# A change to a kernel

A Trainium2 kernel in Tile for eight cores. Each change is traced through the code before it is run; then its result is given, and at the end why.

## The inputs

From the reference program:

~~~python
kernel_name = 'mk_vit_tower_postln_d1_tok_img768_r4_d61e68'
~~~

The reference program's inputs, by name, type and shape, before any split over the cores:

~~~text
x: bfloat16 [64, 224, 224, 3]
L0_tok_W: bfloat16 [192, 768]
L0_tok_b: bfloat16 [192]
L0_tok_cls_token: bfloat16 [1, 1, 192]
L0_tok_pos_embed: bfloat16 [1, 197, 192]
L0_attn_w_in: bfloat16 [768, 192]
L0_attn_w_conv: bfloat16 [384, 1, 4]
L0_attn_w_xproj: bfloat16 [33, 384]
L0_attn_w_dt: bfloat16 [384, 1]
L0_attn_b_dt: bfloat16 [384]
L0_attn_a_log: bfloat16 [384, 16]
L0_attn_d_param: bfloat16 [384]
L0_attn_w_out: bfloat16 [192, 384]
L0_ffn_W_qkv: bfloat16 [576, 192]
L0_ffn_b_qkv: bfloat16 [576]
L0_ffn_W_gate: bfloat16 [8, 192]
L0_ffn_b_gate: bfloat16 [8]
L0_ffn_A: bfloat16 [8, 16, 192]
L0_ffn_B_lora: bfloat16 [8, 576, 16]
L0_ffn_W_proj: bfloat16 [192, 192]
L0_ffn_b_proj: bfloat16 [192]
~~~

## The kernel

This version passes the check below. Parts that the changes do not touch are left out, as marked.

~~~python
from concourse import mybir
BF = mybir.dt.bfloat16
F32 = mybir.dt.float32
F16 = mybir.dt.float16
F32R = mybir.dt.float32r
AL = mybir.AluOpType
AF = mybir.ActivationFunctionType
AX = mybir.AxisListType
NIMG = 8
T = 197
TP = 198
KA, KB = 116, 82
SHIFT = 24.0
QS = (0, 98)
KW = (98, 99)
def input_shard_spec():
    return {"x": (("core_a", "core_b", "hbm"), None, None, None)}
def kernel(tc, ins, outs):
    nc = tc.nc
    out = outs[0]
    mm, tr = nc.tensor.matmul, nc.tensor.transpose
    V, S, G = nc.vector, nc.scalar, nc.gpsimd
    from contextlib import ExitStack
    with ExitStack() as st:
        cp = st.enter_context(tc.sbuf_pool(name="cp", bufs=1))
        wk = st.enter_context(tc.sbuf_pool(name="wk", bufs=2))
        w4 = st.enter_context(tc.sbuf_pool(name="w4", bufs=4))
        pu = st.enter_context(tc.psum_pool(name="pu", bufs=2))
        py = st.enter_context(tc.psum_pool(name="py", bufs=1))
        pm = st.enter_context(tc.psum_pool(name="pm", bufs=3))
        ld_cm = tc.sbuf_pool(name="ld", bufs=1)
        ld = ld_cm.__enter__()
        def psf(p, n):
            t = pm.tile([128, 512], F32, name="mm", tag="mm")
            return t[:p, :n]
        def psb(p, n):
            t = pm.tile([128, 1024], BF, name="mb", tag="mm")
            return t[:p, :n]
        def psh(p, n):
            t = pm.tile([128, 1024], F16, name="mh", tag="mm")
            return t[:p, :n]
        x = ins["x"]
        xts = {}
        def load_x(b):
            for h in range(2):
                t = wk.tile([98, 768], BF, name="xt", tag="xt", bufs=4)
                src = x[b, h * 112:(h + 1) * 112, :, :].rearrange("(i r) (j w) c -> i j r (w c)", r=16, w=16)
                for i in range(7):
                    nc.sync.dma_start(out=t[i * 14:(i + 1) * 14, :].rearrange("p (r q) -> p r q", r=16), in_=src[i])
                xts[b, h] = t
        wtok = ld.tile([96, 2, 768], BF, name="wtok")
        nc.sync.dma_start(out=wtok[:], in_=ins["L0_tok_W"].rearrange("(m p) k -> p m k", p=96))
        load_x(0)
        pos = ld.tile([99, 2, 192], BF, name="pos")
        for h in range(2):
            nc.gpsimd.dma_start(out=pos[:, h, :], in_=ins["L0_tok_pos_embed"][0, QS[h]:QS[h] + 99, :])
# ... lines 57 to 66 left out
        wdt = cp.tile([33, 384], BF, name="wdt")
        nc.sync.dma_start(out=wdt[32:33, :], in_=ins["L0_attn_w_dt"].rearrange("d o -> o d"))
        bdt = cp.tile([128, 3], BF, name="bdt")
        nc.sync.dma_start(out=bdt[:], in_=ins["L0_attn_b_dt"].rearrange("(j p) -> p j", p=128))
        alog = ld.tile([128, 3, 16], BF, name="alog")
        nc.sync.dma_start(out=alog[:], in_=ins["L0_attn_a_log"].rearrange("(j p) n -> p j n", p=128))
        dpar = ld.tile([128, 3], BF, name="dpar")
        nc.sync.dma_start(out=dpar[:], in_=ins["L0_attn_d_param"].rearrange("(j p) -> p j", p=128))
        load_x(1)
        wout = ld.tile([96, 2, 384], BF, name="wout")
        nc.sync.dma_start(out=wout[:], in_=ins["L0_attn_w_out"].rearrange("(m p) k -> p m k", p=96))
        wqkv = ld.tile([96, 6, 192], BF, name="wqkv")
        nc.sync.dma_start(out=wqkv[:], in_=ins["L0_ffn_W_qkv"].rearrange("(m p) k -> p m k", p=96))
        wg = ld.tile([8, 192], BF, name="wg")
        nc.sync.dma_start(out=wg[:], in_=ins["L0_ffn_W_gate"][:, :])
        la = ld.tile([128, 192], BF, name="la")
        nc.sync.dma_start(out=la[:], in_=ins["L0_ffn_A"].rearrange("n r d -> (n r) d"))
        lb = ld.tile([96, 6, 8, 16], BF, name="lb")
        for j in range(6):
            nc.sync.dma_start(out=lb[:, j], in_=ins["L0_ffn_B_lora"][:, j * 96:(j + 1) * 96, :].rearrange("n p r -> p n r"))
        wpj = ld.tile([96, 2, 192], BF, name="wpj")
        nc.sync.dma_start(out=wpj[:], in_=ins["L0_ffn_W_proj"].rearrange("(m p) k -> p m k", p=96))
        ones = ld.tile([128, 128], BF, name="ones")
        V.memset(ones[:], 1.0)
        ident = cp.tile([128, 128], BF, name="ident")
        G.affine_select(out=ident[:], in_=ones[:], pattern=[[-1, 128]], compare_op=AL.is_equal, fill=0.0, base=0, channel_multiplier=1)
        identf = cp.tile([128, 128], F32, name="identf")
        V.tensor_copy(identf[:], ident[:])
        identh = cp.tile([128, 128], F16, name="identh")
        V.tensor_copy(identh[:], ident[:])
        identr = cp.tile([128, 128], F32R, name="identr")
        V.tensor_copy(identr[:], ident[:])
        mhalf = cp.tile([128, 2], F32, name="mhalf")
        V.memset(mhalf[:], -0.5)
        sht = cp.tile([128, 1], F32, name="sht")
        V.memset(sht[:], -SHIFT)
        wtr = ld.tile([96, 2, 768], BF, name="wtr")
        for m in range(2):
            eng = V if m == 0 else G
            eng.tensor_copy(wtr[:, m].rearrange("p (q c) -> p c q", c=3), wtok[:, m].rearrange("p (c q) -> p c q", c=3))
        wtT = cp.tile([128, 6, 192], BF, name="wtT")
        for g in range(2):
            ps = psb(128, 576)
            for kk in range(3):
                for m in range(2):
                    k = g * 3 + kk
                    tr(ps[:, kk * 192 + m * 96: kk * 192 + m * 96 + 96], wtr[:, m, k * 128:(k + 1) * 128], ident[:96, :96])
            S.copy(wtT[:, g * 3:(g + 1) * 3, :].rearrange("p a b -> p (a b)"), ps)
        posT = cp.tile([96, 2, T], F32, name="posT")
        ps = psb(96, 400).rearrange("p (m t) -> p m t", m=2)
        for m in range(2):
            for h in range(2):
                tr(ps[:, m, QS[h]:QS[h] + KW[h]], pos[:KW[h], h, m * 96:(m + 1) * 96], ident[:KW[h], :KW[h]])
        tokbf = cp.tile([96, 2], F32, name="tokbf")
        V.tensor_copy(tokbf[:], tokb[:])
        for m in range(2):
            V.tensor_scalar(posT[:, m, 1:], ps[:, m, 1:T], tokbf[:, m:m + 1], None, op0=AL.add)
            V.tensor_tensor(posT[:, m, 0:1], ps[:, m, 0:1], clsT[:, m:m + 1], op=AL.add)
        wcvf = ld.tile([128, 3, 4], F32, name="wcvf")
        V.tensor_copy(wcvf[:], wcv[:])
        dgC = cp.tile([128, 3, 4, 128], BF, name="dgC")
        for j in range(3):
            for k in range(4):
                G.tensor_scalar(dgC[:, j, k, :], ident[:], wcvf[:, j, k:k + 1], 0.5, op0=AL.mult, op1=AL.mult)
        wiT = cp.tile([96, 2, 768], BF, name="wiT")
        for m in range(2):
            ps = psb(96, 768)
            for j in range(6):
                tr(ps[:, j * 128:(j + 1) * 128], win[:, j, m * 96:(m + 1) * 96], ident[:])
            S.copy(wiT[:, m, 0:384], ps[:, 0:384])
            S.mul(wiT[:, m, 384:768], ps[:, 384:768], 0.5)
        wxf = cp.tile([128, 3, 80], F32, name="wxf")
        G.memset(wxf[:], 0.0)
        ps = psb(128, 108).rearrange("p (j k) -> p j k", j=3)
        for j in range(3):
            tr(ps[:, j, :33], wxp[:, j * 128:(j + 1) * 128], ident[:33, :33])
        V.tensor_copy(wxf[:, :, 32:33], ps[:, :, 0:1])
        V.tensor_copy(wxf[:, :, 0:16], ps[:, :, 1:17])
        V.tensor_copy(wxf[:, :, 64:80], ps[:, :, 17:33])
        amat = cp.tile([128, 3, 16], F32, name="amat")
        S.activation(amat[:], alog[:], AF.Exp)
        V.tensor_scalar(amat[:], amat[:], -1.0, None, op0=AL.mult)
        dparf = cp.tile([128, 3], F32, name="dparf")
        V.tensor_copy(dparf[:], dpar[:])
        dgD = cp.tile([128, 3, 128], F32, name="dgD")
# ... lines 152 to 158 stand in the diff
        for t in ab:
# ... lines 160 to 167 stand in the diff
                for m in range(2):
# ... lines 169 to 174 stand in the diff
            G.memset(wv[:], 0.0)
            G.memset(wv[96:97, 1, :, 16:17], 1.0)
            blq = cp.tile([128, 2, 12, 32], BF, name="blq")
            blv = cp.tile([128, 12, 17], BF, name="blv")
            G.memset(blq[:], 0.0)
            G.memset(blv[:], 0.0)
            bq = ins["L0_ffn_b_qkv"]
            for i in range(2):
                nc.sync.dma_start(out=wq[96:97, 1, i, :, 0:16], in_=bq[i * 192:(i + 1) * 192].rearrange("(o h c) -> o h c", o=1, c=16))
            nc.sync.dma_start(out=wv[96:97, 1, :, 0:16], in_=bq[384:576].rearrange("(o h c) -> o h c", o=1, c=16))
            for i in range(3):
                ps = psb(96, 384).rearrange("p (m k) -> p m k", m=2)
                for m in range(2):
                    for jj in range(2):
                        tr(ps[:, m, jj * 96:(jj + 1) * 96], wqkv[:, i * 2 + jj, m * 96:(m + 1) * 96], ident[:96, :96])
                src = ps.rearrange("p m (h c) -> p m h c", c=16)
                if i < 2:
                    for m in range(2):
                        S.copy(wq[:96, m, i, :, 0:16], src[:, m])
                else:
                    for m in range(2):
                        S.copy(wv[:96, m, :, 0:16], src[:, m])
                ps = psb(128, 192)
                for jj in range(2):
                    tr(ps[:, jj * 96:(jj + 1) * 96], lb[:, i * 2 + jj].rearrange("p n r -> p (n r)"), ident[:96, :96])
# ... lines 200 to 205 stand in the diff
            ps = psb(96, 272).rearrange("p (m k) -> p m k", m=2)
            for m in range(2):
# ... lines 208 to 213 stand in the diff
                for j in range(2):
                    tr(ps[:, m, j * 96:(j + 1) * 96], wpj[:, j, m * 96:(m + 1) * 96], ident[:96, :96])
            S.copy(wpT[:], ps)
            rI = cp.tile([97, 192], BF, name="rI")
            G.memset(rI[:96, 0:96], 0.0)
# ... lines 219 to 384 stand in the diff
            for m in range(2):
# ... lines 386 to 392 stand in the diff
            ps = psf(99, 384).rearrange("p (h e) -> p h e", h=2)
            for h in range(2):
                for j in range(3):
                    mm(ps[:, h, :], yz[:, j, bb, QS[h]:QS[h] + 99], W["woT"][:, j, :], start=(j == 0), stop=False)
# ... lines 397 to 407 stand in the diff
            yield
            ps = psf(99, 272).rearrange("p (h e) -> p h e", h=2)
            for h in range(2):
                for m in range(2):
                    kk = 96 + m
# ... lines 413 to 438 stand in the diff
            ps = psf(99, 408).rearrange("p (h e) -> p h e", h=2)
            for h in range(2):
                for m in range(2):
# ... lines 442 to 480 stand in the diff
                mm(ps[:, h, :], hT1[:97, 1, QS[h]:QS[h] + 99], W["rI"][:], start=True, stop=False)
# ... lines 482 to 547 stand in the diff
~~~

## The check

Each version is built for the chip and then run in the instruction-level simulator with its race detector on. The run must end, and the outputs must be finite and agree with the reference within bounds. A version can fail by a data race, a semaphore race, a deadlock, NaN or inf, wrong values, a read of memory that it has not written, or a refusal by the build. The simulator fills memory that was never written with NaN and refuses most reads of bytes that still belong to an earlier tile. Tile gives a tile its slot at its first write; tiles of one tag take their slots in the order in which the code first writes them, while other ready work may be reordered; a deadlock over slots is found when the kernel is built. The race detector takes semaphore waits and drains, with what follows from them, as order. Queue order serves between TensorE's matmuls and transposes, except in the row-tile case below; on another engine it does not order a compute instruction's write after an earlier compute instruction's read, whatever the distance. It also counts as data races, when nothing orders them, two engines on one PSUM bank and 32-partition quadrant, reads included; two matmuls from different row tiles of one tiling mode into one bank and quadrant; and two Pool instructions in which different Q7 cores both read or both write the same 16 partitions, the cores being counted from each operand's start partition. A wait on an engine's compute instruction covers its earlier compute instructions. Most reads of SBUF or PSUM bytes last written under another tensor's name are refused, padding included.

## Change 1, to the kernel above

~~~diff
--- before.py
+++ after.py
@@ -152,7 +152,7 @@
         for j in range(3):
             V.tensor_scalar(dgD[:, j, :], ident[:], dparf[:, j:j + 1], None, op0=AL.mult)
         xT = [cp.tile([128, 6, 2, T], BF, name=f"xT{p}") for p in range(1)]
-        ab = [cp.tile([128, 2, 8, TP], F32, name=f"ab{p}") for p in range(2)]
+        ab = [cp.tile([128, 2, 4, TP], F32, name=f"ab{p}") for p in range(3)]
         h1T = [cp.tile([97, 2, T], F16, name=f"h1T{p}") for p in range(3)]
         for t in xT:
             G.memset(t[:, :, :, 0:1], 0.0)
@@ -160,8 +160,8 @@
             G.memset(t[:, :, :, 0:1], 0.0)
         for t in h1T:
             G.memset(t[96:97], 1.0)
+        W = {}
         def late_setup():
-            W = {}
             woT = cp.tile([128, 3, 192], F32R, name="woT")
             ps = psb(128, 576).rearrange("p (j k) -> p j k", j=3)
             for j in range(3):
@@ -169,6 +169,7 @@
                     tr(ps[:, j, m * 96:(m + 1) * 96], wout[:, m, j * 128:(j + 1) * 128], ident[:96, :96])
             S.copy(woT[:], ps)
             W["woT"] = woT
+            yield
             wq = cp.tile([97, 2, 2, 12, 32], BF, name="wq")
             wv = cp.tile([97, 2, 12, 17], BF, name="wv")
             G.memset(wq[:], 0.0)
@@ -200,6 +201,7 @@
                 src = ps.rearrange("p (h c) -> p h c", c=16)
                 dst = blq[:, i, :, 0:16] if i < 2 else blv[:, :, 0:16]
                 S.mul(dst, src, 2.0)
+                yield
             wga = cp.tile([97, 2, 136], BF, name="wga")
             G.memset(wga[96:97], 0.0)
             nc.sync.dma_start(out=wga[96:97, 1, 0:8], in_=ins["L0_ffn_b_gate"].rearrange("(o n) -> o n", o=1))
@@ -208,6 +210,7 @@
                 tr(ps[:, m, 0:8], wg[:, m * 96:(m + 1) * 96], ident[:8, :8])
                 tr(ps[:, m, 8:136], la[:, m * 96:(m + 1) * 96], ident[:])
             S.copy(wga[:96], ps)
+            yield
             wpT = cp.tile([96, 2, 192], BF, name="wpT")
             ps = psb(96, 384).rearrange("p (m k) -> p m k", m=2)
             for m in range(2):
@@ -219,166 +222,243 @@
             G.tensor_copy(rI[:96, 96:192], ident[:96, :96])
             nc.sync.dma_start(out=rI[96:97, :], in_=ins["L0_ffn_b_proj"].rearrange("(o n) -> o n", o=1))
             W.update(wq=wq, wv=wv, blq=blq, blv=blv, wga=wga, wpT=wpT, rI=rI)
-            return W
-        def front(p, res):
-            xt_ = xT[0]
-            for bb in range(2):
-                for h in range(2):
-                    xt = xts[2 * p + bb, h]
-                    ps = psb(128, 588).rearrange("p (k t) -> p k t", k=6)
-                    for k in range(6):
-                        tr(ps[:, k, :], xt[:, k * 128:(k + 1) * 128], ident[:98, :98])
-                    dst = xt_[:, :, bb, 1 + h * 98:1 + h * 98 + 98]
-                    if h == 0:
-                        S.copy(dst, ps)
-                    else:
-                        V.tensor_copy(dst, ps)
-                    yield
+            yield
+        def fl(ap):
+            return ap.rearrange("p b t -> p (b t)")
+        def front(p, r):
+            halves = [(bb, h) for bb in range(2) for h in range(2)]
+            pend = None
+            for bb, h in halves:
+                xt = xts[2 * p + bb, h]
+                if pend is not None:
+                    pend()
+                ps = psb(128, 588).rearrange("p (k t) -> p k t", k=6)
+                for k in range(6):
+                    tr(ps[:, k, :], xt[:, k * 128:(k + 1) * 128], ident[:98, :98])
+                dst = xT[0][:, :, bb, 1 + h * 98:1 + h * 98 + 98]
+                pend = (lambda d=dst, q=ps: S.copy(d, q))
+                yield
+            pend()
+            if p < 3:
+                load_x(2 * p + 2)
+                load_x(2 * p + 3)
+            yield
             hh = wk.tile([96, 2, 2, TP], BF, name="hh", tag="hh", bufs=3)
             hl = wk.tile([96, 2, 2, TP], BF, name="hl", tag="hl", bufs=3)
             G.memset(hh[:, :, :, T:], 0.0)
             G.memset(hl[:, :, :, T:], 0.0)
-            for m in range(2):
+            r.update(hh=hh, hl=hl)
+            def embed(m):
                 ps = psf(96, 394)
                 for k in range(6):
-                    mm(ps, wtT[:, k, m * 96:(m + 1) * 96], xt_[:, k].rearrange("p b t -> p (b t)"), start=(k == 0), stop=(k == 5))
+                    mm(ps, wtT[:, k, m * 96:(m + 1) * 96], xT[0][:, k].rearrange("p b t -> p (b t)"), start=(k == 0), stop=(k == 5))
+                return ps
+            def hadd(m, ps):
                 hf = wk.tile([96, 2, T], F32, name="hf", tag="hf", bufs=1)
                 V.tensor_tensor(hf[:], ps.rearrange("p (b t) -> p b t", b=2), posT[:, m:m + 1, :].to_broadcast([96, 2, T]), op=AL.add)
-                G.tensor_copy(hh[:, m, :, 0:T], hf[:])
+                return hf
+            def hsplit(m, hf):
+                S.copy(hh[:, m, :, 0:T], hf[:])
                 G.tensor_tensor(hl[:, m, :, 0:T], hf[:], hh[:, m, :, 0:T], op=AL.subtract)
-                yield
-            res.update(hh=hh, hl=hl)
-            yield from mamba_in(p, hh, hl, res)
-        def fl(ap):
-            return ap.rearrange("p b t -> p (b t)")
+            e0 = embed(0)
+            yield
+            f0 = hadd(0, e0)
+            e1 = embed(1)
+            yield
+            hsplit(0, f0)
+            f1 = hadd(1, e1)
+            yield
+            hsplit(1, f1)
+            yield
+            yield from mamba_in(p, r)
+        def inproj(r, c):
+            ps = psf(128, 2 * TP)
+            i = 0
+            for m in range(2):
+                for t in (r["hh"], r["hl"]):
+                    mm(ps, wiT[:, m, c * 128:(c + 1) * 128], fl(t[:, m]), start=(i == 0), stop=(i == 3))
+                    i += 1
+            return ps
         def silu(dst, ps):
             th = wk.tile([128, 2 * TP], F32, name="th", tag="th", bufs=2)
             S.activation(th[:], ps, AF.Tanh)
             V.scalar_tensor_tensor(dst, th[:], 1.0, ps, op0=AL.add, op1=AL.mult)
-        def mamba_in(p, hh, hl, res):
-            r = dict(hh=hh, hl=hl)
-            xs = wk.tile([128, 3, 2, TP], F32, name="xs", tag="xs")
-            zs = wk.tile([128, 3, 2, TP], F32, name="zs", tag="zs")
-            def inproj(c):
-                ps = psf(128, 2 * TP)
-                i = 0
-                for m in range(2):
-                    for t in (hh, hl):
-                        mm(ps, wiT[:, m, c * 128:(c + 1) * 128], fl(t[:, m]), start=(i == 0), stop=(i == 3))
-                        i += 1
-                return ps
+        def zgate(r):
+            r["zs"] = [None] * 3
             for j in range(3):
+                ps = inproj(r, 3 + j)
+                yield
+                zs = wk.tile([128, 2, TP], F32, name="zs", tag="zs", bufs=3)
+                silu(fl(zs[:]), ps)
+                r["zs"][j] = zs
+                yield
+        def mamba_in(p, r):
+            xs = [wk.tile([128, 2, TP], F32, name="xs", tag="xs", bufs=5) for _ in range(3)]
+            x0 = [None] * 3
+            def split(j, ps):
                 x0h = wk.tile([128, 2, 3 + TP], BF, name="x0h", tag="x0h")
                 x0l = wk.tile([128, 2, 3 + TP], BF, name="x0l", tag="x0l")
                 G.memset(x0h[:, :, 0:3], 0.0)
                 G.memset(x0l[:, :, 0:3], 0.0)
-                ps = inproj(j)
                 pv = ps.rearrange("p (b t) -> p b t", b=2)
                 S.copy(x0h[:, :, 3:], pv)
                 V.tensor_tensor(x0l[:, :, 3:], pv, x0h[:, :, 3:], op=AL.subtract)
+                x0[j] = (x0h, x0l)
+            def conv(j):
                 ps = psf(128, 2 * TP)
                 i = 0
-                for k in range(4):
-                    for t in (x0h, x0l):
+                for t in x0[j]:
+                    for k in range(4):
                         mm(ps, dgC[:, j, k, :], t[:, :, k:k + TP], start=(i == 0), stop=(i == 7))
                         i += 1
-                silu(fl(xs[:, j]), ps)
-                yield
+                return ps
+            i0 = inproj(r, 0)
+            yield
+            split(0, i0)
+            i1 = inproj(r, 1)
+            yield
+            split(1, i1)
+            c0 = conv(0)
+            yield
+            silu(fl(xs[0][:]), c0)
+            i2 = inproj(r, 2)
+            yield
+            split(2, i2)
+            c1 = conv(1)
+            yield
+            silu(fl(xs[1][:]), c1)
+            c2 = conv(2)
+            yield
+            silu(fl(xs[2][:]), c2)
+            yield
             ps = psf(80, 2 * TP)
             for j in range(3):
-                mm(ps, wxf[:, j, :], fl(xs[:, j]), start=(j == 0), stop=(j == 2))
+                mm(ps, wxf[:, j, :], fl(xs[j][:]), start=(j == 0), stop=(j == 2))
+            yield
             pj = wk.tile([80, 2, TP], F16, name="pj", tag="pj")
-            V.tensor_copy(fl(pj[:]), ps)
+            S.copy(fl(pj[:]), ps)
             scr = nc.dram_tensor(f"cscr{p}", [2, 16, TP], F16)
             nc.sync.dma_start(out=scr[:, :, :].rearrange("b n t -> n b t"), in_=pj[64:80])
             cbcs = []
             for bb in range(2):
-                cbc = wk.tile([128, 16, TP], F16, name="cbc", tag="cbc", bufs=3)
+                cbc = wk.tile([128, 16, TP], F16, name="cbc", tag="cbc", bufs=4)
                 nc.sync.dma_start(out=cbc[:].rearrange("p n t -> p (n t)"),
                                   in_=scr[bb:bb + 1].rearrange("o n t -> o (n t)").to_broadcast([128, 16 * TP]))
                 cbcs.append(cbc)
             yield
-            bps = psh(KA, 64).rearrange("p (q n) -> p q n", n=16)
-            bT = wk.tile([KA, 4, 16], F16, name="bT", tag="bT")
-            Ms = []
+            bps = psh(KA, 64).rearrange("p (i b n) -> p i b n", n=16, b=2)
+            bT = wk.tile([KA, 2, 2, 16], F16, name="bT", tag="bT")
             for bb in range(2):
-                tr(bps[:, 2 * bb, :], pj[0:16, bb, 0:KA], identh[:16, :16])
-                tr(bps[:KB, 2 * bb + 1, :], pj[0:16, bb, KA:TP], identh[:16, :16])
-                V.tensor_copy(bT[:, 2 * bb], bps[:, 2 * bb])
-                V.tensor_copy(bT[:KB, 2 * bb + 1], bps[:KB, 2 * bb + 1])
-                MA = wk.tile([KA, 16, KA], F16, name="MA", tag="MA", bufs=3)
-                MB = wk.tile([KB, 16, KB], F16, name="MB", tag="MB", bufs=3)
-                for i, (Mt, k) in enumerate(((MA, KA), (MB, KB))):
-                    G.affine_select(out=Mt[:], in_=bT[:k, 2 * bb + i].unsqueeze(2).to_broadcast([k, 16, k]),
-                                    pattern=[[0, 16], [-1, k]], compare_op=AL.is_equal, fill=0.0, base=0, channel_multiplier=1)
-                Ms.append((MA, MB))
-                yield
-            dt = wk.tile([128, 3, 2, TP], F32, name="dt", tag="dt")
+                tr(bps[:, 0, bb, :], pj[0:16, bb, 0:KA], identh[:16, :16])
+                tr(bps[:KB, 1, bb, :], pj[0:16, bb, KA:TP], identh[:16, :16])
+            yield
+            V.tensor_copy(bT[:, 0], bps[:, 0])
+            V.tensor_copy(bT[:KB, 1], bps[:KB, 1])
+            dt = [wk.tile([128, 2, TP], F32, name="dt", tag="dt", bufs=4) for _ in range(3)]
             dtx = wk.tile([128, 3, 2, TP], F16, name="dtx", tag="dtx", bufs=1)
             for j in range(3):
                 ps = psf(128, 2 * TP)
                 mm(ps, wdt[32:33, j * 128:(j + 1) * 128], fl(pj[32:33]), start=True, stop=True)
-                S.activation(fl(dt[:, j]), ps, AF.Softplus, bias=bdt[:, j:j + 1])
-                V.tensor_tensor(fl(dtx[:, j]), fl(dt[:, j]), fl(xs[:, j]), op=AL.mult)
+                S.activation(fl(dt[j][:]), ps, AF.Softplus, bias=bdt[:, j:j + 1])
+            yield
+            Ms = []
+            def mk(bb, i):
+                if i == 0:
+                    Ms.append([])
+                k = (KA, KB)[i]
+                Mt = wk.tile([k, 16, k], F16, name="Mt", tag=f"M{i}", bufs=4)
+                G.affine_select(out=Mt[:], in_=bT[:k, i, bb].unsqueeze(2).to_broadcast([k, 16, k]),
+                                pattern=[[0, 16], [-1, k]], compare_op=AL.is_equal, fill=0.0, base=0, channel_multiplier=1)
+                Ms[bb].append(Mt)
+            V.tensor_tensor(fl(dtx[:, 0]), fl(dt[0][:]), fl(xs[0][:]), op=AL.mult)
+            mk(0, 0)
+            yield
+            V.tensor_tensor(fl(dtx[:, 1]), fl(dt[1][:]), fl(xs[1][:]), op=AL.mult)
+            V.tensor_tensor(fl(dtx[:, 2]), fl(dt[2][:]), fl(xs[2][:]), op=AL.mult)
             yield
             dT = wk.tile([KA, 4, 384], F16, name="dT", tag="dT")
+            pend = None
             for bb in range(2):
                 for i, (o, k) in enumerate(((0, KA), (KA, KB))):
+                    if pend:
+                        pend()
                     ps = psh(k, 384)
                     for j in range(3):
                         tr(ps[:, j * 128:(j + 1) * 128], dtx[:, j, bb, o:o + k], identh[:])
-                    S.copy(dT[:k, 2 * bb + i, :], ps)
-                yield
-            for j in range(3):
-                silu(fl(zs[:, j]), inproj(3 + j))
-                yield
-            r.update(xs=xs, zs=zs, cbc=cbcs, M=Ms, dt=dt, dT=dT)
-            res.update(r)
-            yield
-        cnt = [0]
-        def scan(p, r, res):
-            yz = wk.tile([128, 3, 2, TP], F32R, name="yz", tag="yz", bufs=1)
-            for j in range(3):
+                    pend = (lambda d=dT[:k, 2 * bb + i, :], q=ps: S.copy(d, q))
+                    if (bb, i) != (0, 0):
+                        mk(bb, i)
+                    yield
+            pend()
+            r.update(xs=xs, cbc=cbcs, M=Ms, dt=dt, dT=dT)
+            yield
+        def dec(g):
+            p, q = divmod(g, 24)
+            j, q = divmod(q, 8)
+            return p, j, q // 2, q % 2
+        ub, hb, gb, yb = {}, {}, {}, {}
+        def emit_exp(k, half):
+            p, j, nq, _ = dec(2 * k)
+            a = ab[k % 3]
+            for n in (2 * half, 2 * half + 1):
+                S.activation(a[:, :, n, 1:], res[p]["dt"][j][:, :, 1:], AF.Exp, scale=amat[:, j, 4 * nq + n:4 * nq + n + 1])
+        def emit_u(g):
+            p, j, nq, bb = dec(g)
+            r = res[p]
+            u = pu.tile([128, 1024], F32, name="u")
+            MA, MB = r["M"][bb]
+            la_ = r["dT"][:KA, bb * 2, j * 128:(j + 1) * 128]
+            lb_ = r["dT"][:KB, bb * 2 + 1, j * 128:(j + 1) * 128]
+            n0 = nq * 4
+            uv = u[:, 0:4 * TP].rearrange("p (s t) -> p s t", t=TP)
+            mm(uv[:, 0:3, 0:KA], la_, MA[:, n0:n0 + 3, :], start=True, stop=True)
+            mm(uv[:, 3, 0:KA], la_, MA[:, n0 + 3, :], start=True, stop=True)
+            mm(uv[:, 0:2, KA:], lb_, MB[:, n0:n0 + 2, :], start=True, stop=True)
+            mm(uv[:, 2:4, KA:], lb_, MB[:, n0 + 2:n0 + 4, :], start=True, stop=True)
+            ub[g] = u
+        def emit_scan(g):
+            p, j, nq, bb = dec(g)
+            H = w4.tile([128, 4, TP], F32R, name="H", bufs=4)
+            a = ab[(g // 2) % 3]
+            V.tensor_tensor_scan(H[:].rearrange("p s t -> p (s t)"), a[:, bb].rearrange("p s t -> p (s t)"),
+                                 ub.pop(g)[:, 0:4 * TP], 0.0, op0=AL.mult, op1=AL.add)
+            hb[g] = H
+        def emit_mult(g):
+            p, j, nq, bb = dec(g)
+            H = hb[g]
+            G.tensor_tensor(H[:], H[:], res[p]["cbc"][bb][:, 4 * nq:4 * nq + 4, :], op=AL.mult)
+        def emit_y(g):
+            p, j, nq, bb = dec(g)
+            H = hb.pop(g)
+            if nq == 0 and bb == 0:
                 yps = py.tile([128, 512], F32, name="yps")
-                mm(yps[:, :2 * TP], dgD[:, j, :], fl(r["xs"][:, j]), start=True, stop=False)
-                for nq in range(4):
-                    if nq % 2 == 0:
-                        a = ab[cnt[0] % 2]
-                        cnt[0] += 1
-                    for n in range(4 * nq, 4 * nq + 4):
-                        S.activation(a[:, :, n % 8, 1:], r["dt"][:, j, :, 1:], AF.Exp, scale=amat[:, j, n:n + 1])
-                    for bb in range(2):
-                        u = pu.tile([128, 1024], F32, name="u")
-                        MA, MB = r["M"][bb]
-                        la_ = r["dT"][:KA, bb * 2, j * 128:(j + 1) * 128]
-                        lb_ = r["dT"][:KB, bb * 2 + 1, j * 128:(j + 1) * 128]
-                        n0 = nq * 4
-                        uv = u[:, 0:4 * TP].rearrange("p (s t) -> p s t", t=TP)
-                        mm(uv[:, 0:3, 0:KA], la_, MA[:, n0:n0 + 3, :], start=True, stop=True)
-                        mm(uv[:, 0:2, KA:], lb_, MB[:, n0:n0 + 2, :], start=True, stop=True)
-                        mm(uv[:, 3, 0:KA], la_, MA[:, n0 + 3, :], start=True, stop=True)
-                        mm(uv[:, 2:4, KA:], lb_, MB[:, n0 + 2:n0 + 4, :], start=True, stop=True)
-                        H = w4.tile([128, 4, TP], F32, name="H", bufs=3)
-                        V.tensor_tensor_scan(H[:].rearrange("p s t -> p (s t)"), a[:, bb, n0 % 8:n0 % 8 + 4, :].rearrange("p s t -> p (s t)"),
-                                             u[:, 0:4 * TP], 0.0, op0=AL.mult, op1=AL.add)
-                        gt = w4.tile([128, 4, TP], F32R, name="gt", bufs=3)
-                        G.tensor_tensor(gt[:], H[:], r["cbc"][bb][:, n0:n0 + 4, :], op=AL.mult)
-                        for s in range(4):
-                            mm(yps[:, bb * TP:(bb + 1) * TP], identr[:], gt[:, s, :], start=False, stop=(nq == 3 and s == 3 and bb == 1))
-                        yield
-                V.tensor_tensor(fl(yz[:, j]), yps[:, :2 * TP], fl(r["zs"][:, j]), op=AL.mult)
-            res["yz"] = yz
-        def ln(ps, dst):
+                mm(yps[:, :2 * TP], dgD[:, j, :], fl(res[p]["xs"][j][:]), start=True, stop=False)
+                yb[0] = yps
+            yps = yb[0]
+            for s in range(4):
+                mm(yps[:, bb * TP:(bb + 1) * TP], identr[:], H[:, s, :], start=False, stop=(nq == 3 and s == 3 and bb == 1))
+        def emit_yz(g):
+            p, j, nq, bb = dec(g)
+            if nq == 3 and bb == 1:
+                if j == 0:
+                    res[p]["yz"] = wk.tile([128, 3, 2, TP], F32R, name="yz", tag="yz", bufs=1)
+                V.tensor_tensor(fl(res[p]["yz"][:, j]), yb[0][:, :2 * TP], fl(res[p]["zs"][j][:]), op=AL.mult)
+        def lnorm(ps, dst):
+            hs = at.tile([99, 2, 192], F32, name="hs", tag="hs")
+            S.copy(hs[:], ps)
             stt = w4.tile([99, 2, 6], F32, name="stt")
             mv = w4.tile([99, 2, 2], F32, name="mv")
             rs = w4.tile([99, 2], F32, name="rs")
             for h in range(2):
-                V.bn_stats(stt[:, h, :], ps[:, h, :])
+                V.bn_stats(stt[:, h, :], hs[:, h, :])
                 V.bn_aggr(mv[:, h, :], stt[:, h, :])
+            yield
             G.tensor_scalar(rs[:], mv[:, :, 1], 1e-5, None, op0=AL.add)
             G.tensor_tensor(rs[:], rs[:], mhalf[:99], op=AL.pow)
-            for h in range(2):
-                V.tensor_scalar(dst[:, h, :], ps[:, h, :], mv[:, h, 0:1], rs[:, h:h + 1], op0=AL.subtract, op1=AL.mult)
+            yield
+            for h in range(2):
+                V.tensor_scalar(dst[:, h, :], hs[:, h, :], mv[:, h, 0:1], rs[:, h:h + 1], op0=AL.subtract, op1=AL.mult)
+            yield
         def transp(src, dt_, idn):
             t = pm.tile([128, 512 if dt_ == F32 else 1024], dt_, name="mt", tag="mm")
             ps = t[:96, :400].rearrange("p (m t) -> p m t", m=2)
@@ -386,7 +466,9 @@
                 for h in range(2):
                     tr(ps[:, m, QS[h]:QS[h] + KW[h]], src[:KW[h], h, m * 96:(m + 1) * 96], idn[:KW[h], :KW[h]])
             return ps[:, :, :T]
-        def attn(p, bb, r, W):
+        lock = [False]
+        def attn(p, bb):
+            r = res[p]
             b = 2 * p + bb
             yz = r["yz"]
             mine = at.tile([99, 2, 192], BF, name="mine", tag="mine")
@@ -397,11 +479,12 @@
                 for m in range(2):
                     for i, t in enumerate((r["hh"], r["hl"])):
                         mm(ps[:, h, m * 96:(m + 1) * 96], t[:, m, bb, QS[h]:QS[h] + 99], ident[:96, :96], start=False, stop=(m == 1 and i == 1))
+            yield
             h1 = at.tile([99, 2, 192], F32, name="h1", tag="h1")
-            ln(ps, h1)
-            yield
+            yield from lnorm(ps, h1)
             hT1 = h1T[b % 3]
             ps = transp(h1, F32, identf)
+            yield
             S.copy(hT1[:96], ps)
             hL = at.tile([96, 2, T], F16, name="hL", tag="hL")
             V.tensor_tensor(hL[:], ps, hT1[:96], op=AL.subtract)
@@ -413,26 +496,32 @@
                     mm(ps[:, h, :], hT1[:kk, m, QS[h]:QS[h] + 99], W["wga"][:kk, m, :], start=(m == 0), stop=False)
                 for m in range(2):
                     mm(ps[:, h, 0:8], hL[:, m, QS[h]:QS[h] + 99], W["wga"][:96, m, 0:8], start=False, stop=(m == 1))
+            yield
+            gl = at.tile([99, 2, 136], F32, name="gl", tag="gl")
+            S.copy(gl[:], ps)
             mx = w4.tile([99, 2, 8], F32, name="mx")
             for h in range(2):
-                V.max(mx[:, h, :], ps[:, h, 0:8])
+                V.max(mx[:, h, :], gl[:, h, 0:8])
             ex = w4.tile([99, 2, 8], F32, name="ex")
-            V.tensor_tensor(ex[:], ps[:, :, 0:8], mx[:, :, 0:1].to_broadcast([99, 2, 8]), op=AL.subtract)
+            V.tensor_tensor(ex[:], gl[:, :, 0:8], mx[:, :, 0:1].to_broadcast([99, 2, 8]), op=AL.subtract)
+            yield
             S.activation(ex[:], ex[:], AF.Exp)
             sm = w4.tile([99, 2, 1], F32, name="sm")
             V.reduce_sum(sm[:], ex[:], axis=AX.X)
             V.reciprocal(sm[:], sm[:])
             mk = w4.tile([99, 2, 8], F32, name="mk")
-            V.tensor_tensor(mk[:], ps[:, :, 0:8], mx[:, :, 1:2].to_broadcast([99, 2, 8]), op=AL.is_ge)
+            V.tensor_tensor(mk[:], gl[:, :, 0:8], mx[:, :, 1:2].to_broadcast([99, 2, 8]), op=AL.is_ge)
             V.tensor_tensor(mk[:], mk[:], ex[:], op=AL.mult)
             V.tensor_tensor(mk[:], mk[:], sm[:].to_broadcast([99, 2, 8]), op=AL.mult)
             ad = at.tile([99, 2, 128], F16, name="ad", tag="ad")
             for h in range(2):
-                V.tensor_tensor(ad[:, h].rearrange("p (n r) -> p n r", r=16), ps[:, h, 8:136].rearrange("p (n r) -> p n r", r=16),
+                V.tensor_tensor(ad[:, h].rearrange("p (n r) -> p n r", r=16), gl[:, h, 8:136].rearrange("p (n r) -> p n r", r=16),
                                 mk[:, h, :].unsqueeze(2).to_broadcast([99, 8, 16]), op=AL.mult)
+            yield
             ps = psh(128, 200)
             for h in range(2):
                 tr(ps[:, QS[h]:QS[h] + KW[h]], ad[:KW[h], h, :], identh[:KW[h], :KW[h]])
+            yield
             adT = at.tile([128, T], F16, name="adT", tag="adT")
             S.copy(adT[:], ps[:, :T])
             yield
@@ -442,39 +531,70 @@
                     kk = 96 + m
                     mm(ps[:, h, :], hT1[:kk, m, QS[h]:QS[h] + 99], W["wv"][:kk, m].rearrange("p h c -> p (h c)"), start=(m == 0), stop=False)
                 mm(ps[:, h, :], adT[:, QS[h]:QS[h] + 99], W["blv"][:].rearrange("p h c -> p (h c)"), start=False, stop=True)
+            yield
             v = at.tile([99, 2, 12, 17], F16, name="v", tag="v")
             S.copy(v[:].rearrange("p h a c -> p h (a c)"), ps)
-            yield
             qk = at.tile([128, 3, 2, T], F16, name="qk", tag="qk")
-            for g in range(3):
+            on = at.tile([99, 2, 12, 16], F16, name="on", tag="on")
+            def qkp(g):
                 ps = psf(128, 394).rearrange("p (i t) -> p i t", i=2)
                 for i in range(2):
                     for m in range(2):
                         kk = 96 + m
                         mm(ps[:, i, :], W["wq"][:kk, m, i, 4 * g:4 * g + 4].rearrange("p h c -> p (h c)"), hT1[:kk, m, :], start=(m == 0), stop=False)
                     mm(ps[:, i, :], W["blq"][:, i, 4 * g:4 * g + 4].rearrange("p h c -> p (h c)"), adT[:], start=False, stop=True)
-                S.copy(qk[:, g], ps)
-                yield
-            O = pm.tile([128, 512], F32, name="O", tag="mm")
-            Ov = O[:99, :408].rearrange("p (h a c) -> p h a c", h=2, c=17)
-            for hd in range(12):
+                return ps
+            def score(hd):
                 g, jj = hd // 4, hd % 4
                 ps = psf(99, 394).rearrange("p (k t) -> p k t", k=2)
                 for kh in range(2):
                     mm(ps[:, kh, :], qk[32 * jj:32 * jj + 32, g, 1, QS[kh]:QS[kh] + 99], qk[32 * jj:32 * jj + 32, g, 0, :], start=True, stop=True)
-                P = w4.tile([99, 2, T], BF, name="P")
-                S.activation(P[:], ps, AF.Exp, bias=sht[:99], scale=0.25)
-                for qh in range(2):
-                    for kh in range(2):
-                        mm(Ov[:, qh, hd, :], P[:KW[kh], kh, QS[qh]:QS[qh] + 99], v[:KW[kh], kh, hd, :], start=(kh == 0), stop=(kh == 1))
+                return ps
+            def pv(g, P):
+                O = pm.tile([128, 512], F32, name="O", tag="mm")
+                Ov = O[:99, :136].rearrange("p (h a c) -> p h a c", h=2, c=17)
+                for jj in range(4):
+                    for qh in range(2):
+                        for kh in range(2):
+                            mm(Ov[:, qh, jj, :], P[:KW[kh], jj, kh, QS[qh]:QS[qh] + 99], v[:KW[kh], kh, 4 * g + jj, :], start=(kh == 0), stop=(kh == 1))
+                return Ov
+            def norm(g, Ov):
+                rl = w4.tile([99, 2, 4, 1], F32, name="rl")
+                V.reciprocal(rl[:], Ov[:, :, :, 16:17])
+                V.tensor_tensor(on[:, :, 4 * g:4 * g + 4, :], Ov[:, :, :, 0:16], rl[:].to_broadcast([99, 2, 4, 16]), op=AL.mult)
+            q0 = qkp(0)
+            yield
+            S.copy(qk[:, 0], q0)
+            q1 = qkp(1)
+            yield
+            S.copy(qk[:, 1], q1)
+            q2 = qkp(2)
+            yield
+            S.copy(qk[:, 2], q2)
+            sc = score(0)
+            yield
+            Ps, O = [None] * 3, None
+            for hd in range(12):
+                g, jj = divmod(hd, 4)
+                if jj == 0:
+                    Ps[g] = w4.tile([99, 4, 2, T], BF, name="P", bufs=3)
+                S.activation(Ps[g][:, jj], sc, AF.Exp, bias=sht[:99], scale=0.25)
+                if O is not None:
+                    norm(g - 1, O)
+                    O = None
+                if hd < 11:
+                    sc = score(hd + 1)
+                if jj == 0 and g > 0:
+                    O = pv(g - 1, Ps[g - 1])
                 yield
-            rl = w4.tile([99, 2, 12, 1], F32, name="rl")
-            V.reciprocal(rl[:], Ov[:, :, :, 16:17])
-            on = at.tile([99, 2, 192], F16, name="on", tag="on")
-            for h in range(2):
-                V.tensor_tensor(on[:, h].rearrange("p (a c) -> p a c", c=16), Ov[:, h, :, 0:16], rl[:, h].to_broadcast([99, 12, 16]), op=AL.mult)
+            O = pv(2, Ps[2])
+            yield
+            norm(2, O)
+            yield
+            ps = transp(on[:].rearrange("p h a c -> p h (a c)"), F16, identh)
+            yield
             oT = at.tile([96, 2, T], F16, name="oT", tag="oT")
-            S.copy(oT[:], transp(on, F16, identh))
+            S.copy(oT[:], ps)
             yield
             ps = psf(99, 384).rearrange("p (h e) -> p h e", h=2)
             for h in range(2):
@@ -482,66 +602,92 @@
                 for m in range(2):
                     mm(ps[:, h, :], oT[:, m, QS[h]:QS[h] + 99], W["wpT"][:, m, :], start=False, stop=False)
                 mm(ps[:, h, 0:96], hT1[:96, 0, QS[h]:QS[h] + 99], ident[:96, :96], start=False, stop=True)
-            ln(ps, mine)
-            send(b, mine)
-            yield
-        def send(b, mine):
+            yield
+            yield from lnorm(ps, mine)
+            while lock[0]:
+                yield
+            lock[0] = True
             every = at.tile([99, 8, 384], BF, name="every", tag="every", bufs=1)
             with tc.collective(replica_groups=[list(range(8))], shared_outs=[every[:]], sems=1) as cc:
+                yield
                 (recv,) = cc.sems
                 cc.remote_dma_broadcast_einops(every[:], mine[:].rearrange("p h e -> p (h e)"), remote_sem=recv, repeat="R p f -> S p R f")
                 cc.wait_inc(recv, 16, acquire=[every[:]])
+            lock[0] = False
             ev = every[:].rearrange("p r (h e) -> p r h e", h=2)
             ov = out.rearrange("(r b) t e -> t r b e", b=8)
             for h in range(2):
-                eng = nc.sync
-                eng.dma_start(out=ov[QS[h]:QS[h] + KW[h], :, b, :], in_=ev[:KW[h], :, h, :])
-        def run(g, n=10 ** 9):
-            for _ in range(n):
-                try:
-                    next(g)
-                except StopIteration:
-                    return False
-            return True
-        def seq2(p):
-            for bb in range(2):
-                yield from attn(p, bb, res[p], W)
-        def rr(*gs):
-            gs = list(gs)
-            while gs:
-                for g in list(gs):
+                nc.sync.dma_start(out=ov[QS[h]:QS[h] + KW[h], :, b, :], in_=ev[:KW[h], :, h, :])
+            yield
+        class Bg:
+            def __init__(self, gen, rate):
+                self.gen, self.rate, self.acc, self.done = gen, rate, 0.0, False
+            def hop(self):
+                if not self.done:
                     try:
-                        next(g)
+                        next(self.gen)
                     except StopIteration:
-                        gs.remove(g)
-                        continue
-                    yield
+                        self.done = True
+                return not self.done
+        def drain(bs):
+            while any([b.hop() for b in bs]):
+                pass
         res = [dict() for _ in range(4)]
-        run(front(0, res[0]))
-        W = {}
-        for p in range(4):
+        ET = mybir.EngineType
+        with tc.manual_schedule(engines={ET.PE, ET.Activation, ET.DVE, ET.Pool}):
+            drain([Bg(front(0, res[0]), 1)])
             bg = []
-            if p == 0:
-                def ls():
-                    W.update(late_setup())
-                    yield
-                bg.append((1, ls()))
-            if p < 3:
-                load_x(2 * p + 2)
-                load_x(2 * p + 3)
-                bg.append((22, front(p + 1, res[p + 1])))
-            if p > 0:
-                bg.append((50, seq2(p - 1)))
-            acc = [0.0] * len(bg)
-            for _ in scan(p, res[p], res[p]):
-                for i, (n, g) in enumerate(bg):
-                    acc[i] += n / 21.0
-                    while acc[i] >= 1:
-                        acc[i] -= 1
-                        run(g, 1)
-            for n, g in bg:
-                run(g)
-            if p == 0:
-                ld_cm.__exit__(None, None, None)
-                at = st.enter_context(tc.sbuf_pool(name="at", bufs=2, reuse_waits="tile"))
-        run(rr(attn(3, 0, res[3], W), attn(3, 1, res[3], W)))
+            fronts = None
+            setup = Bg(late_setup(), 0.5)
+            N = 96
+            for half in range(2):
+                emit_exp(0, half)
+            emit_u(0)
+            attns = []
+            for i in range(N + 3):
+                p, q = divmod(i, 24)
+                if i < N and q == 0:
+                    drain([b for b in bg if b is fronts])
+                    if p == 1:
+                        drain([setup])
+                        ld_cm.__exit__(None, None, None)
+                        at = st.enter_context(tc.sbuf_pool(name="at", bufs=2, reuse_waits="tile"))
+                    bg = [b for b in bg if not b.done]
+                    bg.append(Bg(zgate(res[p]), 0.4))
+                    if p == 0:
+                        bg.append(setup)
+                    if p < 3:
+                        fronts = Bg(front(p + 1, res[p + 1]), 1.45)
+                        bg.append(fronts)
+                if q == 3 and p > 0 and i < N:
+                    drain(attns)
+                    attns = [Bg(attn(p - 1, bb), 1.7) for bb in range(2)]
+                    bg += attns
+                if i + 1 < N:
+                    if q == 23:
+                        drain([fronts])
+                    emit_u(i + 1)
+                if 0 <= i - 1 < N:
+                    emit_mult(i - 1)
+                if 0 <= i - 3 < N:
+                    emit_yz(i - 3)
+                for b in bg:
+                    b.acc += b.rate
+                    if b.acc >= 1:
+                        b.acc -= 1
+                        b.hop()
+                if i < N:
+                    emit_scan(i)
+                    k = i // 2 + 1
+                    if 2 * k < N:
+                        if k % 12 == 0:
+                            drain([fronts])
+                        emit_exp(k, i % 2)
+                if 0 <= i - 2 < N:
+                    emit_y(i - 2)
+                for b in bg:
+                    if b.acc >= 1:
+                        b.acc -= 1
+                        b.hop()
+            drain(attns)
+            drain([Bg(attn(3, bb), 1) for bb in range(2)])
~~~

### Trace

1. Hunks in order.
 - `ab` goes from two [128,2,8,TP] tiles to three [128,2,4,TP] tiles.
 - `W = {}` moves out, and `late_setup` gains yields.
 - `front`, `inproj`, `zgate` and `mamba_in` are cut into hops. A PSUM tile written in one hop is usually read in the next. `xs` has 5 bufs, `zs` 3, `dt` 4, `cbc` 4, `M0`/`M1` 4.
 - `scan` becomes `emit_exp/u/scan/mult/y/yz`. H is multiplied in place as F32R.
 - `lnorm` copies PSUM to `hs`. `attn` is cut into hops, with `gl`, a P tile per head group and an O tile per group.
 - The send sits under `lock`, with a yield inside `tc.collective`.
 - The driver becomes one loop under `tc.manual_schedule(engines={PE, Activation, DVE, Pool})`, with hop rates 0.4, 0.5, 1.45 and 1.7.

2. `ab`: group k writes `ab[k % 3]`, and scan g reads `ab[(g // 2) % 3]`, which is the same tile. At iteration i, `emit_exp(i//2+1, i%2)` reuses the tile of group k-3, whose two scans were emitted earlier. Column 0 is zeroed by the loop over `ab`, with `t[:, :, :, 0:1]` fitting the new shape. Tile adds the waits. Closed.

3. H and u: `emit_u(i+1)` takes the second `u` slot, and the older one is freed by scan i-1, emitted an iteration before. H has 4 slots; `emit_y(i-2)` closes each H two iterations after its scan, so scan i needs only `emit_y(i-4)`. The in-place Pool product lies between scan and matmul, all tracked. `yps` has one slot: g=8 opens it at i=10 after the hop in which `emit_yz(7)` was emitted, also i=10 but earlier. Closed.

4. Is `zs` ready for `emit_yz`? `zgate` at 0.4 hops at q=2, 4, 7, 9, 12, 14. `zs[0]` is emitted at q=4 and read at q=10; `zs[1]` at q=9, read at q=18; `zs[2]` at q=14, read two iterations after q=23. It is written in time.

5. Is `yz` ready for `attn`? The last product of p-1 is emitted at q=2 and the attns are made at q=3. W is filled because `drain([setup])` runs at p=1, q=0. `at` is entered there too, before the first attn hop.

6. `dt` has 4 slots. The new `dt[0]` takes the free one, `dt[1]` needs the old `dt[0]`, and `dt[2]` needs the old `dt[1]`, whose last reader is `emit_exp(7,1)` at q=13. Front yields counted: four halves (1-4), loads 5, embed 6-9, `i0` 10, `i1` 11, `c0` 12, `i2` 13, `c1` 14, `c2` 15, silu 16, `wxf` 17, `pj` 18, `bps` 19. So the `dt` loop is hop 20. At 1.45 per iteration, 18.85 has accumulated after q=12, so q=13 gives hop 19 in the first hop loop and hop 20 in the second. The second loop stands after `emit_exp(k, i % 2)`, so the exp comes first in ScalarE's order. This one closes, narrowly.

7. Slots of tag "mm": `pm` has bufs=3, and `psf`, `psb`, `psh`, `transp` and O all share the tag. The Trainium skill gives 8 PSUM banks a partition: u takes 2×2, yps 1, mm 3, so there are exactly three mm banks. Question: how many mm tiles are unread at one point when four generators each hold one?

8. Mostly this is harmless. When a held tile is read at the start of a later hop, before that hop writes another, a fourth write on TensorE merely lags until the next reader. For example, `S.copy(qk[:, 0], q0)` frees a bank that a waiting matmul takes. Sc plus O per attn mostly unwinds too: norm of O on VectorE does not wait for later tiles, nor does exp of sc on ScalarE, except at `jj == 0`, where it first writes a P tile and both attns share the 3 slots of P.

9. Another exception is a hop that writes an mm tile and reads it in the same hop on ScalarE: `ps = psf(128, 2 * TP)`, `mm(ps, wdt[32:33, ...` and `S.activation(fl(dt[j][:]), ps, AF.Softplus, ...)`. This is hop 20 of front. If all three banks are then held by tiles whose ScalarE readers come after this Softplus, there is a cycle.

10. State at p=1, q=13 (i=37), `bg` order [zgate, front, attn0, attn1], as the older members are done and filtered at q=0.
 - zgate: hop 5 at q=12 writes `inproj(r, 5)`; hop 6 reads it with `S.activation(th[:], ps, AF.Tanh)` at q=14. It is unread at q=13.
 - attns start at q=3 with 1.7 per iteration, so eleven iterations give 18.7. Depending on rounding at the tenth (1.7·10 = 17), they have made 17 or 18 hops when front's second hop at q=13 runs.
 - attn yields: residual 1, lnorm 2-4, transp 5, hL 6, gate 7, `gl` 8, `ad` 9, tr 10, `adT` 11, v 12, q0 13, q1 14, q2 15, score(0) 16, then hd=0 is 17 and hd=1 is 18. After hop 17 or 18 each attn leaves one `score` tile unread; its reader `S.activation(Ps[g][:, jj], sc, AF.Exp, ...)` belongs to the next hop, after front's in the same pass.

11. First hop loop at i=37: front hop 19 writes `bps`, then attn0 and attn1 read their older tiles and write new sc tiles. Second loop: front's `V.tensor_copy(bT[:, 0], bps[:, 0])` and its partner free `bps`, so any lagging sc gets its bank. The three banks are then zgate's inproj, attn0's sc and attn1's sc, all first written earlier in code than `ps` of dt[0]. `mm(ps, wdt...)` needs a fourth.

12. Can anything free a bank? zgate's reader is Tanh on ScalarE at q=14; attn's readers are Exp on ScalarE in a later hop. All three stand behind the Softplus in ScalarE's written order. Could they overtake it? `manual_schedule` names `ET.Activation`, so on its name the engine keeps the written order; its body is not printed. The skill's PSUM page also calls ScalarE's queue strict FIFO. Softplus waits for the matmul, the matmul for a bank, and the bank for Exp or Tanh behind Softplus. The cycle closes.

13. Does p=0 meet it? There only zgate holds a bank while setup writes and reads within its own hops, so a bank stays free. p=1 is the first case, and p=2 has the same q timing.

14. Remaining places. The `lock` lets one attn open the collective at a time; the other spins by yielding and the holder hops on, so generation ends. A yield inside `tc.collective` puts other work between entry and broadcast; the Trainium skill does not say how that is handled. SBUF: savings (ab 6336, xs 1584, zs 4752, dt 3168, H/gt 6336) nearly match additions (cbc 6336, M 6336, P 6304, hs and gl about 5 KiB), a small growth.

15. Weighing: data orders are carried by Tile, and shapes and lifetimes check out. The strongest finding is the mm-slot cycle at i=37, which follows from the printed hop counts on every run and would be found when the kernel is built. What would undo it is a manual schedule that still lets ScalarE reorder. The forecast is a deadlock over PSUM slots.

Verdict before the run: it deadlocks (chance of passing: 15 in 100).

### Result

The version deadlocked.

~~~text
concourse.bass_interp.DeadlockException: Deadlock detected!
Tile mm_1840 (needed by I-1841, InstMatmult from kernel.py::361) is waiting for a slot of tag 'mm' (without tag= or offset=, a tile's tag is its name) of pool 'pm' (bufs=3); all of that tag's slots are held by mm_1776, mm_1818, mm_1823.
If the tiles on a line above must be live at the same time, raise bufs= for their tag or give some of them another tag.
Core 0, ins I-1842, InstActivation from kernel.py::362 deadlocked waiting for instruction I-1841, InstMatmult from kernel.py::361 to complete in instruction I-1842
Core 0, ins I-1844, InstMatmult from kernel.py::361 deadlocked waiting for instruction I-1841, InstMatmult from kernel.py::361 to start in instruction I-1844
Core 0, ins I-1845, InstActivation from kernel.py::362 deadlocked waiting for instruction I-1844, InstMatmult from kernel.py::361 to complete in instruction I-1845
Core 0, ins I-1845, InstActivation from kernel.py::362 deadlocked waiting for instruction I-1842, InstActivation from kernel.py::362 to start in instruction I-1845
Core 0, ins I-1847, InstMatmult from kernel.py::361 deadlocked waiting for instruction I-1844, InstMatmult from kernel.py::361 to start in instruction I-1847
Core 0, ins I-1848, InstActivation from kernel.py::362 deadlocked waiting for instruction I-1845, InstActivation from kernel.py::362 to start in instruction I-1848
Core 0, ins I-1849, InstActivation from kernel.py::581 deadlocked waiting for instruction I-
~~~

## Trying a fix

Steps 9 to 12 found it: mm_1840 is the first dt tile, written by I-1841 and read by Softplus I-1842; mm_1776, mm_1818 and mm_1823 fit the `zgate` tile and two scores. Ending `zgate` before the attns start, and holding one bank per attn, bounds the live tiles at three.

~~~diff
--- before.py
+++ after.py
@@ -574,5 +574,5 @@
             sc = score(0)
             yield
-            Ps, O = [None] * 3, None
+            Ps = [None] * 3
             for hd in range(12):
                 g, jj = divmod(hd, 4)
@@ -580,11 +580,8 @@
                     Ps[g] = w4.tile([99, 4, 2, T], BF, name="P", bufs=3)
                 S.activation(Ps[g][:, jj], sc, AF.Exp, bias=sht[:99], scale=0.25)
-                if O is not None:
-                    norm(g - 1, O)
-                    O = None
+                if jj == 0 and g > 0:
+                    norm(g - 1, pv(g - 1, Ps[g - 1]))
                 if hd < 11:
                     sc = score(hd + 1)
-                if jj == 0 and g > 0:
-                    O = pv(g - 1, Ps[g - 1])
                 yield
             O = pv(2, Ps[2])
@@ -654,5 +651,6 @@
                         at = st.enter_context(tc.sbuf_pool(name="at", bufs=2, reuse_waits="tile"))
                     bg = [b for b in bg if not b.done]
-                    bg.append(Bg(zgate(res[p]), 0.4))
+                    zg = Bg(zgate(res[p]), 0.4)
+                    bg.append(zg)
                     if p == 0:
                         bg.append(setup)
@@ -662,4 +660,5 @@
                 if q == 3 and p > 0 and i < N:
                     drain(attns)
+                    drain([zg])
                     attns = [Bg(attn(p - 1, bb), 1.7) for bb in range(2)]
                     bg += attns
~~~

Front and each attn now leave at most one mm tile unread and read it before writing the next, so a new tile finds at most two others live. The `zs` slots are free by q=3, since the last product of the previous pair is emitted at q=2. No space is added. The remaining risk is a fault hidden behind the deadlock, above all the `yield` inside `tc.collective`; the slot count itself looks closed. Chance of passing: 66 in 100.

The patched version passed the check.

The run confirms that the patched version builds and passes; it was not run on a chip. It does not prove either hunk alone: ending `zgate` at q=3 removes the third holder at i=37, where no attn has an O tile yet. The patch cures the fault by changing the order in which the code writes the work. It gives up the spread of `zgate` over q=4 to q=14 for p above 0, and the hop between `pv` and `norm` for groups 0 and 1.

## Why change 1 failed

The rule comes from the message and the code: under a kept engine order, a hop that writes a tile and reads it itself needs a free bank beyond those whose readers come later on that engine.

In the kernel before change 1 the softplus lines stand too. There tiles were mostly read in the hop that wrote them, and Tile ordered the work without `manual_schedule`.

On a chip. The build stops while the instructions are being ordered, so no program exists and nothing reaches a chip.

The trace in hindsight. Step 10 decided it, with steps 11 and 12. The recount agrees: front's dt loop is hop 20; 14 × 1.45 = 20.3 puts it at q=13; eleven attn additions give 18.7; zgate's hops fall at q=2, 4, 7, 9, 12, 14. A number in step 4 is false, though the forecast does not rest on it: `zs[2]` is read three iterations after q=23, not two, since `emit_yz(i - 3)` reaches it at q=2 of the next block, as step 5 has it. Step 12 leaned on the name of `manual_schedule`, whose body is not printed; the wait of I-1845 on I-1842 to start fits a kept order on ScalarE but does not prove it, since the two also first write tiles of one tag, `dt`. Step 13's p=1 fits the counts, though the message names no iteration. The yield inside `tc.collective`, left open in step 14, stands unchanged in the patched version, which passed.

To carry over. When generators under a fixed per-engine order share one PSUM tag, count the tiles each leaves unread at every hop. A hop that writes and reads a tile of that tag itself needs one bank beyond those whose readers come later on the same engine or wait for that read in another way.
